# Moving the edge-mark row and next-column loads into the opening layernorm/projection phase, with a reordered VectorE loop there

A Trainium2 kernel in raw Bass, reviewed for correctness before it was run.

## The reference

~~~python
import numpy as np
import jax
import jax.numpy as jnp
def _softmax(x, axis=-1):
    return jax.nn.softmax(x, axis=axis)
def _gelu(x):
    return jax.nn.gelu(x, approximate=True)
def _silu(x):
    return jax.nn.silu(x)
def _sigmoid(x):
    return jax.nn.sigmoid(x)
def _layernorm(x, axis=-1, eps=1e-05):
    m = jnp.mean(x, axis=axis, keepdims=True)
    v = jnp.var(x, axis=axis, keepdims=True)
    return (x - m) / jnp.sqrt(v + eps)
def _scatter_add(tgt, idx, src, axis=0):
    return tgt.at[idx].add(src)
def _segment_sum(src, seg, n):
    return jax.ops.segment_sum(src, seg, n)
kernel_name = 'mk_gnn_preln_d2_gnn_r8_c8a63d'
def setup_inputs(seed: int=0):
    np.random.seed(seed)
    _w = jnp.asarray
    def _rec_inputs():
        import jax
        import jax.numpy as jnp
        _gk = jax.random.key(seed)
        x = -0.0003713 + 1 * jax.random.normal(jax.random.fold_in(_gk, 1), (12500, 128), jnp.float32)
        src = jax.random.randint(jax.random.fold_in(_gk, 2), (400000,), 0, 12500, jnp.int32)
        dst = jnp.minimum((12500 * jax.random.uniform(jax.random.fold_in(_gk, 3), (400000,)) ** 2.0).astype(jnp.int32), 99999)
        _o = jnp.argsort(dst, stable=True)
        src = src[_o]
        dst = dst[_o]
        edge_type_8 = jax.random.randint(jax.random.fold_in(_gk, 12), (400000,), 0, 8, jnp.int32)
        edge_weight = jax.random.uniform(jax.random.fold_in(_gk, 13), (400000,), jnp.float32, 0.0, 1)
        return (x, src, dst, edge_type_8, edge_weight)
    x, src, dst, edge_type_8, edge_weight = _rec_inputs()
    def _L0_gnn_setup():
        import jax, jax.numpy as jnp
        import numpy as np
        N = 12500
        E = 100000
        D = 128
        key = jax.random.key(seed)
        ks = jax.random.split(key, 12)
        s = lambda fan_in: 1.0 / np.sqrt(fan_in)
        return {'h': jax.random.normal(ks[0], (N, D), dtype=jnp.float32), 'w': jax.random.uniform(ks[1], (E,), dtype=jnp.float32), 'src': jax.random.randint(ks[2], (E,), 0, N, dtype=jnp.int32), 'dst': jax.random.randint(ks[3], (E,), 0, N, dtype=jnp.int32), 'W1': jax.random.uniform(ks[4], (2 * D + 1, D), jnp.float32, -s(2 * D + 1), s(2 * D + 1)), 'b1': jnp.zeros((D,), jnp.float32), 'W2': jax.random.uniform(ks[5], (D, D), jnp.float32, -s(D), s(D)), 'b2': jnp.zeros((D,), jnp.float32), 'U1': jax.random.uniform(ks[6], (2 * D, D), jnp.float32, -s(2 * D), s(2 * D)), 'c1': jnp.zeros((D,), jnp.float32), 'U2': jax.random.uniform(ks[7], (D, D), jnp.float32, -s(D), s(D)), 'c2': jnp.zeros((D,), jnp.float32)}
    _L0_gnn_all = _L0_gnn_setup()
    _L0_gnn_in = {k: v for k, v in _L0_gnn_all.items() if k in ('W1', 'b1', 'W2', 'b2', 'U1', 'c1', 'U2', 'c2')}
    del _L0_gnn_all
    def _L1_gnn_setup():
        import jax, jax.numpy as jnp
        import numpy as np
        N_NODES = 12500
        N_EDGES = 75000
        IN_FEAT = 128
        OUT_FEAT = 128
        NUM_RELS = 8
        NUM_BASES = 4
        key = jax.random.key(seed)
        ks = jax.random.split(key, 8)
        h = jax.random.normal(ks[0], (N_NODES, IN_FEAT), dtype=jnp.float32)
        weight = jax.random.normal(ks[1], (NUM_BASES, IN_FEAT, OUT_FEAT), dtype=jnp.float32) * (1.0 / np.sqrt(IN_FEAT))
        w_comp = jax.random.normal(ks[2], (NUM_RELS, NUM_BASES), dtype=jnp.float32) * (1.0 / np.sqrt(NUM_BASES))
        root_weight = jax.random.normal(ks[3], (IN_FEAT, OUT_FEAT), dtype=jnp.float32) * (1.0 / np.sqrt(IN_FEAT))
        bias = jnp.zeros((OUT_FEAT,), dtype=jnp.float32)
        src = jax.random.randint(ks[4], (N_EDGES,), 0, N_NODES, dtype=jnp.int32)
        dst = jax.random.randint(ks[5], (N_EDGES,), 0, N_NODES, dtype=jnp.int32)
        rel_type = jax.random.randint(ks[6], (N_EDGES,), 0, NUM_RELS, dtype=jnp.int32)
        return {'h': h, 'weight': weight, 'w_comp': w_comp, 'root_weight': root_weight, 'bias': bias, 'src': src, 'dst': dst, 'rel_type': rel_type}
    _L1_gnn_all = _L1_gnn_setup()
    _L1_gnn_in = {k: v for k, v in _L1_gnn_all.items() if k in ('weight', 'w_comp', 'root_weight', 'bias')}
    del _L1_gnn_all
    return {'x': x, 'src': src, 'dst': dst, 'edge_type_8': edge_type_8, 'edge_weight': edge_weight, 'L0_gnn_W1': _L0_gnn_in['W1'], 'L0_gnn_b1': _L0_gnn_in['b1'], 'L0_gnn_W2': _L0_gnn_in['W2'], 'L0_gnn_b2': _L0_gnn_in['b2'], 'L0_gnn_U1': _L0_gnn_in['U1'], 'L0_gnn_c1': _L0_gnn_in['c1'], 'L0_gnn_U2': _L0_gnn_in['U2'], 'L0_gnn_c2': _L0_gnn_in['c2'], 'L1_gnn_weight': _L1_gnn_in['weight'], 'L1_gnn_w_comp': _L1_gnn_in['w_comp'], 'L1_gnn_root_weight': _L1_gnn_in['root_weight'], 'L1_gnn_bias': _L1_gnn_in['bias']}
def reference(x, src, dst, edge_type_8, edge_weight, L0_gnn_W1, L0_gnn_b1, L0_gnn_W2, L0_gnn_b2, L0_gnn_U1, L0_gnn_c1, L0_gnn_U2, L0_gnn_c2, L1_gnn_weight, L1_gnn_w_comp, L1_gnn_root_weight, L1_gnn_bias):
    import jax
    import jax.numpy as jnp
    def _L0_gnn_ref(h, w, src, dst, W1, b1, W2, b2, U1, c1, U2, c2):
        import jax, jax.numpy as jnp
        import numpy as np
        N = 12500
        E = 100000
        D = 128
        n = h.shape[0]
        msg_in = jnp.concatenate([h[src], h[dst], w[:, None]], axis=1)
        msg = jax.nn.relu(msg_in @ W1 + b1) @ W2 + b2
        agg = jax.ops.segment_max(msg, dst, num_segments=n)
        deg = jax.ops.segment_sum(jnp.ones((dst.shape[0],), jnp.int32), dst, num_segments=n)
        agg = jnp.where((deg > 0)[:, None], agg, jnp.zeros((), h.dtype))
        upd_in = jnp.concatenate([h, agg], axis=1)
        return jax.nn.relu(upd_in @ U1 + c1) @ U2 + c2
    def _L1_gnn_ref(h, weight, w_comp, root_weight, bias, src, dst, rel_type):
        import jax, jax.numpy as jnp
        import numpy as np
        N_NODES = 12500
        N_EDGES = 75000
        IN_FEAT = 128
        OUT_FEAT = 128
        NUM_RELS = 8
        NUM_BASES = 4
        B, I, O = weight.shape
        R = w_comp.shape[0]
        W = (w_comp @ weight.reshape(B, I * O)).reshape(R, I, O)
        proj = jnp.einsum('ni,rio->nro', h, W)
        msg = proj[src, rel_type]
        agg = jax.ops.segment_sum(msg, dst, num_segments=h.shape[0])
        out = h @ root_weight + agg + bias
        return jax.nn.relu(out)
    h = jnp.maximum(_layernorm(x, axis=-1), 0.0)
    x = x + _L0_gnn_ref(h, edge_weight, src, dst, L0_gnn_W1, L0_gnn_b1, L0_gnn_W2, L0_gnn_b2, L0_gnn_U1, L0_gnn_c1, L0_gnn_U2, L0_gnn_c2)
    h = jnp.maximum(_layernorm(x, axis=-1), 0.0)
    x = x + _L1_gnn_ref(h, L1_gnn_weight, L1_gnn_w_comp, L1_gnn_root_weight, L1_gnn_bias, src, dst, edge_type_8)
    return x
_drawn_inputs = setup_inputs
def setup_inputs(seed=0):
    import zlib
    import numpy as np
    out = dict(_drawn_inputs(seed))
    spreads = {'L0_gnn_b1': (0.0, 0.8),
     'L0_gnn_b2': (0.0, 0.413),
     'L0_gnn_c1': (0.0, 0.1),
     'L0_gnn_c2': (0.0, 0.1),
     'L1_gnn_bias': (0.0, 0.539)}
    factors = {'edge_weight': 130.328, 'L0_gnn_W1': 3.807}
    for name, (base, spread) in spreads.items():
        noise = np.random.default_rng([zlib.crc32(name.encode()), seed]).standard_normal(out[name].shape)
        drawn = base * np.exp(spread * noise) if base else spread * noise
        out[name] = jnp.asarray(drawn.astype(out[name].dtype))
    for name, factor in factors.items():
        out[name] = (out[name] * factor).astype(out[name].dtype)
    return out
~~~

## The kernel before

This version passed the check below.

Parts that the change does not touch are left out, as marked.

~~~python
import concourse.bass as bass
from concourse import mybir
from contextlib import ExitStack
P = 128
GT = 4
GE = GT * P
GPI = 8
TPI = GT * GPI
PPI = GPI // 2
TURN = 2 * GPI
BATCH = 4
AHEAD = 12
HOT = 2
LOGW = 6
W = 1 << LOGW
GPL = 16
LEAD = 4
PPL = GPL // 2
QUAD = 2
BANKS = 4
OCT = 4
BEHIND = 11
# ... lines 23 to 27 left out
def gnn(nc, x, dst, first, last, src_cols, dst_cols, next_cols, type_cols, w, W1, b1, W2, b2, U1, c1, U2, c2,
        basis, comp_t, root, bias, out, n_real):
    fp32, bf16, i32 = mybir.dt.float32, mybir.dt.bfloat16, mybir.dt.int32
    ALU, ACT, AX = mybir.AluOpType, mybir.ActivationFunctionType, mybir.AxisListType
    NP, D = x.shape
    NT = NP // P
    ET = src_cols.shape[1]
    EP = ET * P
    ITERS = ET // TPI
    NGRP = ITERS * GPI
    NPAIR = NGRP // 2
    NB, _, _ = basis.shape
    NR = comp_t.shape[1]
    CH = 7
    NCH = NT // CH
    CW = CH * P
    CA = 4 * P
    MP = 112
    MG = NGRP // MP
    HALF = 2 * GE
    EPS = 1e-5
    LOW = 3.0e38
    FAR = 2.0 ** 20
    assert NT % (2 * CH) == 0 and 7 * MG * GE // 2 <= NP and NGRP % MP == 0 and D == P and ITERS >= 3 and NCH >= 8
    p_tab = nc.dram_tensor("p_tab", (NP, D), fp32).ap()
    q_tab = nc.dram_tensor("q_tab", (NP + W, D), fp32).ap()
    h2_tab = nc.dram_tensor("h2_tab", (NP, D), fp32).ap()
    marks = nc.dram_tensor("marks", (2, EP), bf16).ap()
    relc_tab = nc.dram_tensor("relc_tab", (P, ET), bf16).ap()
    p_rows = p_tab.rearrange("(t p) d -> p t d", p=P)
    q_rows = q_tab[0:NP, :].rearrange("(t p) d -> p t d", p=P)
    h2_rows = h2_tab.rearrange("(t p) d -> p t d", p=P)
    x_rows = x.rearrange("(t p) d -> p t d", p=P)
    out_rows = out.rearrange("(t p) d -> p t d", p=P)
    ctx = ExitStack()
    def sem(name):
        return ctx.enter_context(nc.semaphore(name))
    def tensors(stack, tag=""):
        def sb(name, shape, dt):
            return stack.enter_context(nc.sbuf_tensor(name + tag, shape, dt))
        def ps(name, shape):
            return stack.enter_context(nc.psum_tensor(name + tag, shape, fp32))
        return sb, ps
    def row(v):
        return v.rearrange("(a n) -> a n", a=1)
    def col(v):
        return v.rearrange("(n a) -> n a", a=1)
    def flat(v):
        return v.rearrange("p a d -> p (a d)")
    def pairs(eng, step, lead=1):
        for i in range(lead):
            for u in range(2):
                step(i, u)
        with eng.Fori(lead, NCH // 2 - 1) as i:
            for u in range(2):
                step(i, u)
        for u in range(2):
            step(NCH // 2 - 1, u)
    def sweep(eng, step):
        for s in range(TURN):
            step(0, s)
        with eng.Fori(1, NGRP // TURN - 1) as i:
            for s in range(TURN):
                step(i, s)
        for s in range(TURN):
            step(NGRP // TURN - 1, s)
    def marks_memory(work):
        n = MG * GE
        dI, pI = work[:, 0:n + 1].bitcast(i32), work[:, n:2 * n].bitcast(i32)
        b16 = work[:, 2 * n:2 * n + 3 * n // 2].bitcast(bf16)
        return dI, pI, b16[:, 0:n], b16[:, n:2 * n], b16[:, 2 * n:3 * n]
    def marks_sync(sp, m, base_b):
        dI, pI, cont, lowm, relb = m
        rows = dst[0:EP].rearrange("(p e) -> p e", p=MP)
        sp.dma_start(dI[0:MP, 1:MG * GE + 1], dst[1:EP + 1].rearrange("(p e) -> p e", p=MP)).then_inc(dst_loaded, 16)
        sp.dma_start(dI[0:MP, 0:1], rows[:, 0:1], allow_slow_non_contiguous=True).then_inc(prev_loaded, 16)
        sp.dma_start(base_b[:, :], first.partition_broadcast(P)).then_inc(base_loaded, 16)
    def marks_sync_store(sp, m, wide=False):
        dI, pI, cont, lowm, relb = m
        sp.wait_ge(mark_step, 4 if wide else 3)
        sp.dma_start(marks[0, :].rearrange("(p e) -> p e", p=MP), relb[0:MP, :]).then_inc(marks_stored, 16)
        sp.dma_start(marks[1, :].rearrange("(p e) -> p e", p=MP), lowm[0:MP, :]).then_inc(marks_stored, 16)
    def marks_sync_cols(sp, m):
        dI, pI, cont, lowm, relb = m
        sp.dma_start(dI[:, 0:ET], dst_cols).then_inc(cols_loaded, 16)
        sp.dma_start(pI[:, 0:ET], next_cols).then_inc(next_loaded, 16)
    def marks_sync_end(sp, relc):
        sp.wait_ge(cols_step, 2)
        sp.dma_start(relc_tab, relc).then_inc(relc_stored, 16)
        sp.wait_ge(marks_stored, 32)
        sp.wait_ge(relc_stored, 16)
    def marks_vector(dve, m, wide=False):
        dL = m[0][0:MP, :]
        cont, lowm, relb = (v[0:MP, :] for v in m[2:5])
        dI, pI = dL[:, 1:MG * GE + 1], dL[:, 0:MG * GE]
        g3 = lambda v: v.rearrange("p (g e) -> p g e", e=GE)
        base = g3(dI)[:, :, 0:1].to_broadcast([MP, MG, GE])
        dve.wait_ge(dst_loaded, 16)
        dve.wait_ge(prev_loaded, 16)
        nc.vector.tensor_tensor(cont, dI, pI, ALU.is_equal).then_inc(mark_step, 1)
        dve.wait_ge(mark_step, 1)
        nc.vector.tensor_scalar(lowm, cont, -1.0, LOW, ALU.add, ALU.mult).then_inc(mark_step, 1)
        dve.wait_ge(shift_set, 1)
        nc.vector.scalar_tensor_tensor(out=g3(relb), in0=g3(dI), scalar=shift[0:MP, 0:1], in1=base,
                                       op0=ALU.add, op1=ALU.subtract).then_inc(mark_step, 1)
        if wide:
            dve.wait_ge(mark_step, 2)
            last = g3(dI)[:, :, GE - 1:GE].to_broadcast([MP, MG, GE])
            nc.vector.tensor_tensor(g3(cont), g3(dI), last, ALU.not_equal).then_inc(wide_step, 1)
            dve.wait_ge(wide_step, 1)
            nc.vector.tensor_scalar(cont, cont, FAR, W - 0.5, ALU.mult, ALU.add).then_inc(wide_step, 1)
            dve.wait_ge(wide_step, 2)
            dve.wait_ge(mark_step, 3)
            nc.vector.tensor_tensor(relb, relb, cont, ALU.min).then_inc(mark_step, 1)
    def marks_vector_places(dve, m, base_b, relc):
        dcol, ncol = m[0][:, 0:ET], m[1][:, 0:ET]
        islast = m[2][:, 0:ET]
        g3 = lambda v: v.rearrange("p (g t) -> p g t", t=GT)
        dve.wait_ge(cols_loaded, 16)
        dve.wait_ge(next_loaded, 16)
        dve.wait_ge(base_loaded, 16)
        nc.vector.tensor_tensor(islast, dcol, ncol, ALU.not_equal).then_inc(cols_step, 1)
        nc.vector.scalar_tensor_tensor(out=g3(relc), in0=g3(dcol), scalar=shift[:, 0:1],
                                       in1=base_b[:, :].unsqueeze(2).to_broadcast([P, NGRP, GT]),
                                       op0=ALU.add, op1=ALU.subtract).then_inc(cols_step, 1)
    def marks_vector_lasts(dve, m, relc, relL):
        dve.wait_ge(cols_step, 2)
        nc.vector.scalar_tensor_tensor(out=relL[:, :], in0=relc, scalar=1.0, in1=m[2][:, 0:ET],
                                       op0=ALU.add, op1=ALU.mult).then_inc(cols_step, 1)
        dve.wait_ge(cols_step, 3)
        nc.vector.tensor_scalar(relL[:, :], relL[:, :], -1.0, None, ALU.add).then_inc(cols_step, 1)
        dve.wait_ge(cols_step, 4)
    with ctx:
        keep, _ = tensors(ctx)
        aggT = keep("aggT", [P, NP + W], fp32)
        ident = keep("ident", [P, P], fp32)
        idx0 = keep("idx0", [P, ET], i32)
        win = keep("win", [1, NGRP], i32)
        lane = keep("lane", [P, W], fp32)
        pidx = keep("pidx", [P, 1], fp32)
        shift = keep("shift", [P, 1], fp32)
        npass = keep("npass", [1, 1], i32)
        work = aggT
        dst_loaded = sem("dst_loaded")
        prev_loaded = sem("prev_loaded")
        base_loaded = sem("base_loaded")
        cols_loaded = sem("cols_loaded")
        next_loaded = sem("next_loaded")
        mark_step = sem("mark_step")
        cols_step = sem("cols_step")
        marks_stored = sem("marks_stored")
        relc_stored = sem("relc_stored")
        shift_set = sem("shift_set")
        wide_step = sem("wide_step")
        mark_sems = [dst_loaded, prev_loaded, base_loaded, cols_loaded, next_loaded, mark_step, cols_step,
                     marks_stored, relc_stored, shift_set, wide_step]
        hT = keep("hT", [P, NT * P], fp32)
        estack = ctx.enter_context(ExitStack())
        ekeep, _ = tensors(estack)
        relL = ekeep("relL", [P, ET], bf16)
        with ExitStack() as ph:
            sb, ps = tensors(ph)
            FIRST = 6
            xa = sb("xa0", [P, NT, D], fp32)
            w1a = sb("w1a", [P, D], fp32)
            stat = sb("stat", [P, 2, CH, 6], fp32)
            mv = sb("mv", [P, 2, CH, 2], fp32)
            std = sb("std", [P, 2, CH], fp32)
            rstd = sb("rstd", [P, 2, CH], fp32)
            nmr = sb("nmr", [P, 2, CH], fp32)
            epsc = sb("epsc", [P, 1], fp32)
            hn = sb("hn", [P, 2, CH, D], fp32)
            pr = sb("pr", [P, 2, CW], fp32)
            psH = ps("psH", [P, 2, 1024])
            psP = ps("psP0", [P, 2, 1024])
            x_loaded = [sem(f"x_loaded{n}") for n in range(NCH)]
            w1_loaded = sem("w1_loaded")
            idx_loaded = sem("idx_loaded")
            win_loaded = sem("win_loaded")
            ident_zeroed = sem("ident_zeroed")
            ident_ready = sem("ident_ready")
            eps_ready = sem("eps_ready")
            stats_done = sem("stats_done")
            moments_done = sem("moments_done")
            std_done = sem("std_done")
            rstd_done = sem("rstd_done")
            scaled = sem("scaled")
            normed = sem("normed")
            h_transposed = sem("h_transposed")
            h_kept = sem("h_kept")
            p_done = sem("p_done")
            p_copied = sem("p_copied")
            p_stored = [sem(f"p_stored{n}") for n in range(2)]
            with nc.Block() as block:
                @block.sync
                def _(sp):
                    def load(k):
                        sp.dma_start(xa[:, k * CH:(k + 1) * CH, :], x_rows[:, k * CH:(k + 1) * CH, :]).then_inc(x_loaded[k], 16)
                    load(0)
                    sp.dma_start(w1a[:, :], W1[0:D, :]).then_inc(w1_loaded, 16)
                    for k in range(1, FIRST):
                        load(k)
                    sp.dma_start(win[:, :], row(first)).then_inc(win_loaded, 16)
                    for k in range(NCH):
                        if k + FIRST < NCH:
                            load(k + FIRST)
                        if k + FIRST == NCH:
                            sp.dma_start(idx0[:, :], src_cols).then_inc(idx_loaded, 16)
                        sp.wait_ge(p_copied, k + 1)
                        sp.dma_start(p_rows[:, k * CH:(k + 1) * CH, :],
                                     pr[:, k % 2, :].rearrange("p (t d) -> p t d", t=CH)).then_inc(p_stored[k % 2], 16)
                    sp.wait_ge(idx_loaded, 16)
                    sp.wait_ge(win_loaded, 16)
                    for u in range(2):
                        sp.wait_ge(p_stored[u], 16 * (NCH // 2))
                @block.gpsimd
                def _(pool):
                    pool.memset(ident[:, :], 0.0).then_inc(ident_zeroed, 1)
                    pool.wait_ge(ident_zeroed, 1)
                    pool.affine_select(out=ident[:, :], in_=ident[:, :], compare_op=ALU.not_equal, fill=1.0,
                                       base=0, pattern=[[-1, P]], channel_multiplier=1).then_inc(ident_ready, 1)
                    pool.iota(lane[:, :], pattern=[[1, W]], base=0, channel_multiplier=0,
                              allow_small_or_imprecise_dtypes=True)
                    pool.iota(pidx[:, :], pattern=[[0, 1]], base=0, channel_multiplier=1,
                              allow_small_or_imprecise_dtypes=True)
                    pool.memset(shift[:, :], 0.0).then_inc(shift_set, 1)
                @block.scalar
                def _(act):
                    act.wait_ge(eps_ready, 1)
                    def deviation(k):
                        act.wait_ge(moments_done, k + 1)
                        nc.scalar.activation(std[:, k % 2, :], mv[:, k % 2, :, 1], ACT.Sqrt, bias=epsc[:, 0:1], scale=1.0).then_inc(std_done, 1)
                    def norm(k):
                        act.wait_ge(scaled, k + 1)
                        if k >= 2:
                            act.wait_ge(h_transposed, k - 1)
                        for t in range(CH):
                            ins = nc.scalar.activation(hn[:, k % 2, t, :], xa[:, k * CH + t, :], ACT.Relu,
                                                       bias=nmr[:, k % 2, t:t + 1], scale=rstd[:, k % 2, t:t + 1])
                        ins.then_inc(normed, 1)
                    def keep(k):
                        act.wait_ge(h_transposed, k + 1)
                        nc.scalar.activation(hT[:, k * CW:(k + 1) * CW], psH[:, k % 2, 0:CW], ACT.Copy).then_inc(h_kept, 1)
                    deviation(0)
                    for k in range(NCH):
                        if k + 1 < NCH:
                            deviation(k + 1)
                        norm(k)
                        if k >= 1:
                            keep(k - 1)
                    keep(NCH - 1)
                @block.tensor
                def _(pe):
                    pe.wait_ge(ident_ready, 1)
                    pe.wait_ge(w1_loaded, 16)
# ... lines 283 to 286 left out
                        for t in range(CH):
                            ins = nc.tensor.transpose(psH[:, k % 2, t * P:(t + 1) * P], hn[:, k % 2, t, :], ident[:, :])
                        ins.then_inc(h_transposed, 1)
                    def project(k):
                        pe.wait_ge(h_kept, k + 1)
                        if k >= 2:
                            pe.wait_ge(p_copied, k - 1)
                        for t in range(CH):
                            a = k * CW + t * P
                            ins = nc.tensor.matmul(psP[:, k % 2, t * P:(t + 1) * P], hT[:, a:a + P], w1a[:, :], start=True, stop=True)
                        ins.then_inc(p_done, 1)
                    for k in range(NCH):
                        turn(k)
                        if k >= 1:
                            project(k - 1)
                    project(NCH - 1)
                @block.vector
                def _(dve):
                    nc.vector.memset(epsc[:, :], EPS).then_inc(eps_ready, 1)
                    def moments(k):
                        dve.wait_ge(x_loaded[k], 16)
                        for t in range(CH):
                            ins = nc.vector.bn_stats(stat[:, k % 2, t, :], xa[:, k * CH + t, :])
                        ins.then_inc(stats_done, 1)
                        dve.wait_ge(stats_done, k + 1)
                        for t in range(CH):
                            ins = nc.vector.bn_aggr(mv[:, k % 2, t, :], stat[:, k % 2, t, :])
                        ins.then_inc(moments_done, 1)
                    def scale(k):
                        dve.wait_ge(std_done, k + 1)
                        if k >= 2:
                            dve.wait_ge(normed, k - 1)
                        nc.vector.reciprocal(rstd[:, k % 2, :], std[:, k % 2, :]).then_inc(rstd_done, 1)
                        dve.wait_ge(rstd_done, k + 1)
                        dve.wait_ge(moments_done, k + 1)
                        nc.vector.scalar_tensor_tensor(out=nmr[:, k % 2, :], in0=mv[:, k % 2, :, 0], scalar=-1.0, in1=rstd[:, k % 2, :],
                                                       op0=ALU.mult, op1=ALU.mult).then_inc(scaled, 1)
                    def copy(k):
                        dve.wait_ge(p_done, k + 1)
                        if k >= 2:
                            dve.wait_ge(p_stored[k % 2], 16 * (k // 2))
                        nc.vector.tensor_copy(pr[:, k % 2, :], psP[:, k % 2, 0:CW]).then_inc(p_copied, 1)
                    moments(0)
                    moments(1)
                    for k in range(NCH):
                        scale(k)
                        if k >= 2:
                            copy(k - 2)
                        if k + 2 < NCH:
                            moments(k + 2)
                    copy(NCH - 2)
                    copy(NCH - 1)
        consts_loaded = sem("consts_loaded")
        w1c_loaded = sem("w1c_loaded")
        agg_zeroed = sem("agg_zeroed")
        idx_ready = sem("idx_ready")
        gathered = [sem(f"gathered{n}") for n in range(GPI)]
        places_loaded = [sem(f"places_loaded{n}") for n in range(GPI // 2)]
        masks_loaded = [sem(f"masks_loaded{n}") for n in range(GPI // 2)]
        rows_loaded = [sem(f"rows_loaded{n}") for n in range(GPI // 2)]
        onehot_ready = sem("onehot_ready")
        z_done = sem("z_done")
        relu_done = sem("relu_done")
        msg_done = sem("msg_done")
        scanned = sem("scanned")
        back_done = sem("back_done")
        picks_ready = sem("picks_ready")
        picked = sem("picked")
        added = sem("added")
        tail_loaded = sem("tail_loaded")
        place_ready = sem("place_ready")
        w1b_loaded = sem("w1b_loaded")
        pad_zeroed = sem("pad_zeroed")
        pad_stored = sem("pad_stored")
        lasts_loaded = sem("lasts_loaded")
        q_done = sem("q_done")
        q_copied = sem("q_copied")
        q_stored = [sem(f"q_stored{n}") for n in range(2)]
        pass_step = sem("pass_step")
        edge_sems = [tail_loaded, place_ready, consts_loaded, w1c_loaded, agg_zeroed, idx_ready, *gathered, *rows_loaded, *places_loaded,
                     *masks_loaded, onehot_ready, z_done, relu_done, msg_done, scanned, back_done,
                     picks_ready, picked, added]
        def clear(sems):
            with nc.Block() as block:
                @block.gpsimd
                def _(pool):
                    pool.dma_reset()
                    for s in sems:
                        pool.sem_clear(s)
        def max_edges(tag, again, wide=False):
            WQ = W + wide
            with ExitStack() as ph:
                sb, ps = tensors(ph, tag)
                G = sb("G", [P, GPI, GT, D], fp32)
                Qw = sb("Qw", [WQ + 1, GPI, D], fp32)
                oh = sb("oh", [WQ + 1, GPI, GE], fp32)
                Z = sb("Z", [P, 2, GE], fp32)
                R = sb("R", [P, 2, GE], fp32)
                O = sb("O", [P, 2, GE], fp32)
                E = sb("E", [P, 2, GT, W], fp32)
                pl = sb("pl", [WQ, GPI // 2, HALF], bf16)
                mk = sb("mk", [P, GPI // 2, HALF], bf16)
                idxs = sb("idxs", [P, TURN, GT], i32)
                assert NGRP % TURN == 0
                w2 = sb("w2", [P, D], fp32)
                b1c = sb("b1c", [P, 1], fp32)
                b2b = sb("b2b", [P, D], fp32)
                place = sb("place", [P, 1], fp32)
                if wide:
                    tail = sb("tail", [1, NGRP], i32)
                psZ = ps("psZ", [P, 2, GE])
                psM = ps("psM", [P, 2, GE])
                psB = ps("psB", [P, 2, GE])
                psE = ps("psE", [P, 2, GE])
                opening = not again and not wide
                if opening:
                    w1b = sb("w1b", [P, D], fp32)
                    zrow = sb("zrow", [W, D], fp32)
                    relc = sb("relc", [P, ET], bf16)
                    base_b = sb("base_b", [P, NGRP], i32)
                    ends = sb("ends", [1, NGRP], i32)
                    m = marks_memory(work[:, :])
                    qrow = [flat(Z[:, :, :])[:, 0:CW], flat(O[:, :, :])[:, 0:CW]]
                    psQ = [flat(psM[:, :, :]), flat(psB[:, :, :])]
                with nc.Block() as block:
                    @block.sync
                    def _(sp):
                        if opening:
                            sp.dma_start(w1b[:, :], W1[D:2 * D, :]).then_inc(w1b_loaded, 16)
                            marks_sync(sp, m, base_b)
                            sp.dma_start(ends[:, :], row(last)).then_inc(lasts_loaded, 16)
                            marks_sync_store(sp, m)
                            marks_sync_cols(sp, m)
                            sp.wait_ge(pad_zeroed, 1)
                            sp.dma_start(q_tab[NP:NP + W, :], zrow[:, :]).then_inc(pad_stored, 16)
                        for s in range(GPI):
                            sp.dma_start(Qw[WQ:WQ + 1, s, :], W1[2 * D:2 * D + 1, :]).then_inc(w1c_loaded, 16)
                        sp.dma_start(w2[:, :], W2).then_inc(consts_loaded, 16)
                        sp.dma_start(b1c[:, :], col(b1)).then_inc(consts_loaded, 16)
                        sp.dma_start(b2b[:, :], b2.partition_broadcast(P)).then_inc(consts_loaded, 16)
                        if wide:
                            sp.dma_start(tail[:, :], row(last)).then_inc(tail_loaded, 16)
                            sp.wait_ge(tail_loaded, 16)
                        if opening:
                            for u in range(2):
                                sp.wait_ge(q_stored[u], 16 * (NCH // 2))
                            sp.wait_ge(pad_stored, 16)
                            sp.wait_ge(marks_stored, 32)
                        def step(i, s):
                            k, r = TURN * i + s, s % GPI
                            if there(k - GPI):
                                sp.wait_ge(z_done, k - GPI + 1 + (s % 2 == 0))
                            sp.nop(nofuse=True)
                            r0 = sp.value_load(win[0:1, bass.ds(k, 1)], min_val=0, max_val=NP)
                            sp.dma_start(Qw[0:W, r, :], q_tab[bass.ds(r0, W), :]).then_inc(rows_loaded[r // 2], 16)
                            if wide:
                                r1 = sp.value_load(tail[0:1, bass.ds(k, 1)], min_val=0, max_val=NP)
                                sp.dma_start(Qw[W:WQ, r, :], q_tab[bass.ds(r1, 1), :]).then_inc(rows_loaded[r // 2], 16)
                            if s % 2 == 0:
                                h = r // 2
                                sp.dma_start(oh[WQ:WQ + 1, r:r + 2, :].rearrange("p a e -> p (a e)"),
                                             row(w)[:, bass.ds(k * GE, HALF)]).then_inc(rows_loaded[h], 16)
                                if there(k - GPI):
                                    sp.wait_ge(scanned, k - GPI + 3)
                                    sp.nop(nofuse=True)
                                sp.dma_start(pl[:, h, :], marks[0, bass.ds(k * GE, HALF)].partition_broadcast(WQ)
                                             ).then_inc(places_loaded[h], 16)
                                sp.dma_start(mk[:, h, :], marks[1, bass.ds(k * GE, HALF)].partition_broadcast(P)
                                             ).then_inc(masks_loaded[h], 16)
                        sweep(sp, step)
                        if opening:
                            marks_sync_end(sp, relc[:, :])
                    @block.gpsimd
                    def _(pool):
                        if opening:
                            pool.memset(zrow[:, :], 0.0).then_inc(pad_zeroed, 1)
# ... lines 463 to 552 left out
                    def _(dve):
# ... lines 554 to 597 left out
                        if opening:
                            marks_vector(dve, m)
                            marks_vector_places(dve, m, base_b, relc[:, :])
                            marks_vector_lasts(dve, m, relc[:, :], relL)
                            dve.wait_ge(marks_stored, 32)
# ... lines 603 to 609 left out
                            nc.vector.tensor_scalar(npass[0:1, 0:1], npass[0:1, 0:1], 1.0, None, ALU.add).then_inc(pass_step, 1)
                            dve.wait_ge(pass_step, 4)
                        if not again:
                            nc.vector.memset(aggT[:, 0:NP + W], 0.0).then_inc(agg_zeroed, 1)
                        dve.wait_ge(place_ready, 1)
                        for s in range(HOT):
                            onehot(0, s)
                        dve.wait_ge(consts_loaded, 48)
                        if not again:
                            dve.wait_ge(agg_zeroed, 1)
                        def step(i, s):
                            k = TURN * i + s
                            if not (isinstance(k, int) and k + HOT >= NGRP):
                                onehot(i + (s + HOT) // TURN, (s + HOT) % TURN)
                            if s % BATCH == 0 and not (isinstance(k, int) and k + AHEAD >= NGRP):
                                indices(i + (s + AHEAD) // TURN, (s + AHEAD) % TURN)
                            if there(k - 1):
                                scan(i - (s == 0), (s + TURN - 1) % TURN)
                            if there(k - 2):
                                picks(k - 2, s % 2)
                            if there(k - 3):
                                add(k - 3, (s + 1) % 2)
                        sweep(dve, step)
                        scan(NGRP // TURN - 1, TURN - 1)
                        picks(NGRP - 2, 0)
                        add(NGRP - 3, 1)
                        picks(NGRP - 1, 1)
                        add(NGRP - 2, 0)
                        add(NGRP - 1, 1)
        win_moved = sem("win_moved")
        def move_windows(tag, relL=None, wide=False):
            with ExitStack() as ph:
                sb, _ = tensors(ph, tag)
                if relL is None:
                    spare = hT
                    relL = sb("relLm", [P, ET], bf16)
                else:
                    spare = sb("spare", [P, 7 * MG * GE // 2], fp32)
                relc = sb("relcm", [P, ET], bf16)
                base_b = sb("basem", [P, NGRP], i32)
                m = marks_memory(spare[:, :])
                with nc.Block() as block:
                    @block.sync
                    def _(sp):
                        marks_sync(sp, m, base_b)
                        marks_sync_store(sp, m, wide)
                        marks_sync_cols(sp, m)
                        marks_sync_end(sp, relc[:, :])
                    @block.vector
                    def _(dve):
                        step = 0 if wide else W
                        nc.vector.tensor_scalar(win[0:1, :], win[0:1, :], float(step), float(NP), ALU.add, ALU.min).then_inc(win_moved, 1)
                        nc.vector.tensor_scalar(shift[:, :], shift[:, :], -float(step), None, ALU.add).then_inc(shift_set, 1)
                        marks_vector(dve, m, wide)
                        marks_vector_places(dve, m, base_b, relc[:, :])
                        marks_vector_lasts(dve, m, relc[:, :], relL)
        def enter():
            for eng in (nc.sync, nc.gpsimd, nc.tensor, nc.scalar, nc.vector):
                eng.nop(nofuse=True)
        def passes():
            return nc.values_load(npass[0:1, 0:1], min_val=1, max_val=NP // W + 1)
        max_edges("", False)
        more = passes()
        with nc.If(more > 1):
            enter()
            clear(mark_sems + edge_sems)
            move_windows("_w", relL, True)
            max_edges("_w", False, True)
            with nc.Fori(1, more):
                clear(mark_sems + edge_sems)
                move_windows("_a", relL)
                max_edges("_a", True)
        nc.end_ifs()
        estack.close()
        xkeep, _ = tensors(ctx)
        xa = xkeep("xa", [P, NT, D], fp32)
        with ExitStack() as ph:
            sb, ps = tensors(ph)
            u1 = sb("u1", [P, 2, D], fp32)
            u2 = sb("u2", [P, D], fp32)
            rootw = sb("rootw", [P, D], fp32)
            c1c = sb("c1c", [P, 1], fp32)
            biasc = sb("biasc", [P, 1], fp32)
            c2b = sb("c2b", [P, D], fp32)
            epsd = sb("epsd", [P, 1], fp32)
            y1 = sb("y1", [P, CW], fp32)
            hn2 = sb("hn2", [P, 2, CH, D], fp32)
            hs2 = sb("hs2", [P, CW], fp32)
            hr2 = sb("hr2", [P, 2, CW], fp32)
            sq2 = sb("sq2", [P, CW], fp32)
            xsum2 = sb("xsum2", [P, CH], fp32)
            xvar2 = sb("xvar2", [P, CH], fp32)
            std2 = sb("std2", [P, CH], fp32)
# ... lines 703 to 729 left out
            loads = [(u1[:, 0, :], U1[0:D, :]), (u1[:, 1, :], U1[D:2 * D, :]), (u2[:, :], U2), (rootw[:, :], root),
                     (c1c[:, :], col(c1)), (biasc[:, :], col(bias)), (c2b[:, :], c2.partition_broadcast(P))]
            with nc.Block() as block:
                @block.sync
# ... lines 734 to 889 left out
        def sum_edges(tag):
            with ExitStack() as ph:
                sb, ps = tensors(ph, tag)
                L1I = NGRP // GPL
                GN, SN = GPL * GT * D, 2 * 2 * GT * NB * W
                NOCT = NPAIR // OCT
                assert NGRP % GPL == 0 and L1I >= 3 and GN + SN <= NT * P
                G = hT[:, 0:GN].rearrange("p (s j d) -> p s j d", s=GPL, j=GT)
                S = [hT[:, GN:GN + SN].rearrange("p (c t b w) -> p c t b w", c=2, t=2 * GT, b=NB),
# ... lines 899 to 910 left out
                V = sb("V", [P, NB, D], fp32)
# ... lines 912 to 916 left out
                A = sb("A", [P, 2, NB, OCT, 2 * W], fp32)
# ... lines 918 to 927 left out
                with nc.Block() as block:
                    @block.sync
                    def _(sp):
                        sp.dma_start(V[:, :, :], basis.rearrange("b i o -> i b o")).then_inc(l1_consts, 16)
                        for b in range(NB):
                            sp.dma_start(compb[:, b, :], comp_t[b, :].partition_broadcast(P)).then_inc(l1_consts, 16)
                        def step(i, q):
                            if q % OCT == 0:
# ... lines 936 to 1075 left out
        with nc.If(more > 1):
            enter()
            clear(mark_sems)
            with nc.Block() as block:
                @block.sync
                def _(sp):
                    sp.dma_start(win[:, :], row(first)).then_inc(win_reset, 16)
                @block.vector
                def _(dve):
# ... lines 1085 to 1142 left out
_INS = ['x', 'dst', 'first', 'last', 'src_cols', 'dst_cols', 'next_cols', 'type_cols', 'w', 'W1', 'b1', 'W2', 'b2', 'U1', 'c1',
        'U2', 'c2', 'basis', 'comp_t', 'root', 'bias']
def kernel(x, src, dst, edge_type_8, edge_weight, L0_gnn_W1, L0_gnn_b1, L0_gnn_W2, L0_gnn_b2, L0_gnn_U1, L0_gnn_c1,
# ... lines 1146 to 1160 left out
    ins = {
        'x': np.pad(x, ((0, n_pad - n), (0, 0))), 'dst': np.pad(dst_pad, (1, 0), constant_values=-1),
        'first': dst_pad[::GE], 'last': dst_pad[GE - 1::GE], 'src_cols': columns(padded(src, 0)), 'dst_cols': columns(dst_pad),
        'next_cols': columns(np.pad(dst_pad, (0, 1), constant_values=-1)[1:]), 'type_cols': columns(padded(kind, 0)),
        'w': padded(w, 0),
        'W1': L0_gnn_W1, 'b1': L0_gnn_b1, 'W2': L0_gnn_W2, 'b2': L0_gnn_b2, 'U1': L0_gnn_U1, 'c1': L0_gnn_c1,
# ... lines 1167 to 1170 left out
    for name in _INS:
        a = np.ascontiguousarray(ins[name])
        arrays[f"in_{name}"] = a
        args.append(nc.dram_tensor(f"in_{name}", a.shape, mybir.dt.from_np(a.dtype), kind="ExternalInput").ap())
    args.append(nc.dram_tensor("out_x", (n_pad, d), mybir.dt.float32, kind="ExternalOutput").ap())
# ... lines 1176 to 1179 left out
~~~

## The change

The edge phase opened by waiting for the sorted destination rows and next-destination columns. These loads now go out on the sync queue near the end of the layernorm/projection phase, into `aggT`, which is idle until the edge phase. The next-column view moves by one element, so that it shares no column with the row view and can be loaded before the row marks are computed. In the first phase VectorE also computes the moments of chunk k+2 before it copies out chunk k-2, so that ScalarE's input is ready sooner.

~~~diff
--- before.py
+++ after.py
@@ -95,23 +95,27 @@
         n = MG * GE
         dI, pI = work[:, 0:n + 1].bitcast(i32), work[:, n:2 * n].bitcast(i32)
         b16 = work[:, 2 * n:2 * n + 3 * n // 2].bitcast(bf16)
         return dI, pI, b16[:, 0:n], b16[:, n:2 * n], b16[:, 2 * n:3 * n]
-    def marks_sync(sp, m, base_b):
+    def marks_sync_rows(sp, m):
         dI, pI, cont, lowm, relb = m
         rows = dst[0:EP].rearrange("(p e) -> p e", p=MP)
         sp.dma_start(dI[0:MP, 1:MG * GE + 1], dst[1:EP + 1].rearrange("(p e) -> p e", p=MP)).then_inc(dst_loaded, 16)
         sp.dma_start(dI[0:MP, 0:1], rows[:, 0:1], allow_slow_non_contiguous=True).then_inc(prev_loaded, 16)
+    def marks_sync(sp, m, base_b):
+        marks_sync_rows(sp, m)
         sp.dma_start(base_b[:, :], first.partition_broadcast(P)).then_inc(base_loaded, 16)
     def marks_sync_store(sp, m, wide=False):
         dI, pI, cont, lowm, relb = m
         sp.wait_ge(mark_step, 4 if wide else 3)
         sp.dma_start(marks[0, :].rearrange("(p e) -> p e", p=MP), relb[0:MP, :]).then_inc(marks_stored, 16)
         sp.dma_start(marks[1, :].rearrange("(p e) -> p e", p=MP), lowm[0:MP, :]).then_inc(marks_stored, 16)
+    def marks_sync_next(sp, m):
+        dI, pI, cont, lowm, relb = m
+        sp.dma_start(pI[:, 1:ET + 1], next_cols).then_inc(next_loaded, 16)
     def marks_sync_cols(sp, m):
         dI, pI, cont, lowm, relb = m
         sp.dma_start(dI[:, 0:ET], dst_cols).then_inc(cols_loaded, 16)
-        sp.dma_start(pI[:, 0:ET], next_cols).then_inc(next_loaded, 16)
     def marks_sync_end(sp, relc):
         sp.wait_ge(cols_step, 2)
         sp.dma_start(relc_tab, relc).then_inc(relc_stored, 16)
         sp.wait_ge(marks_stored, 32)
@@ -139,9 +143,9 @@
             dve.wait_ge(wide_step, 2)
             dve.wait_ge(mark_step, 3)
             nc.vector.tensor_tensor(relb, relb, cont, ALU.min).then_inc(mark_step, 1)
     def marks_vector_places(dve, m, base_b, relc):
-        dcol, ncol = m[0][:, 0:ET], m[1][:, 0:ET]
+        dcol, ncol = m[0][:, 0:ET], m[1][:, 1:ET + 1]
         islast = m[2][:, 0:ET]
         g3 = lambda v: v.rearrange("p (g t) -> p g t", t=GT)
         dve.wait_ge(cols_loaded, 16)
         dve.wait_ge(next_loaded, 16)
@@ -232,8 +236,10 @@
                         if k + FIRST < NCH:
                             load(k + FIRST)
                         if k + FIRST == NCH:
                             sp.dma_start(idx0[:, :], src_cols).then_inc(idx_loaded, 16)
+                            marks_sync_rows(sp, marks_memory(work[:, :]))
+                            marks_sync_next(sp, marks_memory(work[:, :]))
                         sp.wait_ge(p_copied, k + 1)
                         sp.dma_start(p_rows[:, k * CH:(k + 1) * CH, :],
                                      pr[:, k % 2, :].rearrange("p (t d) -> p t d", t=CH)).then_inc(p_stored[k % 2], 16)
                     sp.wait_ge(idx_loaded, 16)
@@ -329,12 +335,12 @@
                     moments(0)
                     moments(1)
                     for k in range(NCH):
                         scale(k)
+                        if k + 2 < NCH:
+                            moments(k + 2)
                         if k >= 2:
                             copy(k - 2)
-                        if k + 2 < NCH:
-                            moments(k + 2)
                     copy(NCH - 2)
                     copy(NCH - 1)
         consts_loaded = sem("consts_loaded")
         w1c_loaded = sem("w1c_loaded")
@@ -412,9 +418,9 @@
                     @block.sync
                     def _(sp):
                         if opening:
                             sp.dma_start(w1b[:, :], W1[D:2 * D, :]).then_inc(w1b_loaded, 16)
-                            marks_sync(sp, m, base_b)
+                            sp.dma_start(base_b[:, :], first.partition_broadcast(P)).then_inc(base_loaded, 16)
                             sp.dma_start(ends[:, :], row(last)).then_inc(lasts_loaded, 16)
                             marks_sync_store(sp, m)
                             marks_sync_cols(sp, m)
                             sp.wait_ge(pad_zeroed, 1)
@@ -652,8 +658,9 @@
                     @block.sync
                     def _(sp):
                         marks_sync(sp, m, base_b)
                         marks_sync_store(sp, m, wide)
+                        marks_sync_next(sp, m)
                         marks_sync_cols(sp, m)
                         marks_sync_end(sp, relc[:, :])
                     @block.vector
                     def _(dve):
~~~

## The check

The check is the build for the chip, then a run in the instruction-level simulator with its race detector on. The run must end, and the outputs must be finite and agree with the reference within bounds. The ways it can end:

A. it passes
B. a data race: two accesses to the same memory (SBUF, PSUM or DRAM) that nothing orders, a PSUM bank conflict among them
C. a semaphore race: a wait that different increments can meet, or an increment or clear that is not ordered with a wait and can change what the wait sees
D. deadlock or hang: instructions wait on each other for ever, whether the build finds the cycle, the simulator stops, or the run times out
E. NaN or inf turns up in an output or on the way
F. wrong values: finite, but they differ from the reference by more than the check allows
G. a read of memory that was never written or still holds another tile's data, or an access out of bounds
H. the build refuses the kernel: no space, an operand or instruction that the hardware rules do not allow, or a check of the builder such as low-precision accumulation
I. the chip stops the program with an error

## The review, before the run

Sizes: 400000 edges give NGRP = 784, MG = 7, n = MG*GE = 3584, ET = 3136, NT = 98, NCH = 14.

**Scratch layout (the riskiest part).**
- `dI` is `work[:, 0:n + 1]` and `pI` is `work[:, n:2 * n]`, so they share column 3584.
- The row load `dI[0:MP, 1:MG * GE + 1]` writes columns 1..3584. With the old `pI[:, 0:ET]`, an early next-column load would overwrite that shared column before VectorE reads it.
- The new `pI[:, 1:ET + 1]` covers columns 3585..6720, clear of `dI` and below the bf16 marks at 7168. 3137 ≤ 3584, so it stays in bounds.
- The reader moved too: `ncol` is `m[1][:, 1:ET + 1]`.

Apart from the moved loads, the visible code there never uses `aggT`. Outside the marks work, its first other writer is the `aggT` memset in `max_edges`. VectorE issues that after its marks work and `dve.wait_ge(marks_stored, 32)`, by which point it has also waited on all the loads.

**Loads crossing the block boundary.** SP does not wait for them in the first block, but every reader does. `marks_vector` waits `dst_loaded` and `prev_loaded`; `marks_vector_places` waits `next_loaded`. These semaphores live in `ctx`, and `shift_set` already crosses the same boundary. Each gets one increment of 16 against a wait of 16.

**Overwrite of `dI` by `dst_cols`.** `marks_sync_cols` still follows `sp.wait_ge(mark_step, 3)`. That step follows VectorE's waits on both row loads and its reads of them, so write-after-write and write-after-read are ordered. `islast` reuses `cont` only after `cols_loaded`, which is behind the same wait.

**Later passes.** `move_windows` calls `marks_sync` (rows plus base), store, `marks_sync_next`, cols. Every semaphore is incremented as before. `clear(mark_sems + edge_sems)` comes after all these loads were waited for. With `spare = hT`, the width 7n/2 = 12544 equals NT*P.

**VectorE reorder, hazards.**
- `moments(k+2)` overwrites `stat` and `mv` slot k%2. `scale(k)` has just waited `moments_done` k+1, so the old `stat` reads are done. It also waited `std_done` k+1, so ScalarE's read of `mv` is done.
- `scale(k)`'s own read of `mv` precedes `bn_aggr(k+2)` on the same queue, with a `stats_done` wait between. Trips k = 0 and 1 already ran in this order with no copy between.
- `std` slot reuse: `deviation(k+2)` waits `moments(k+2)`, which still follows the reciprocal in `scale(k)`.
- `rstd` and `nmr` are guarded by `normed` k-1. `psP` and `pr` keep their `p_copied` and `p_stored` guards. `psH` and `psP` occupy four banks each, and moments touch no PSUM.

**VectorE reorder, deadlock.**
- `moments(k+2)` waits only `x_loaded[k+2]` and its own stats. For k+2 ≥ 6, SP issues that load in trip k-4 after `p_copied` reaches k-4, meaning `copy(k-5)`. VectorE finished `copy(k-3)` before this point, so there are two chunks of slack.
- `copy(k-2)` needs `project(k-2)`, which needs `norm(k-1)` and `keep(k-2)`. Those need `scale(k-1)` and `moments(k)`, already issued. No cycle.
- The loop has the same copies and moments as before, so the final counts of 14 are unchanged.

**SP placement.** `k + FIRST == NCH` holds exactly once, at k = 8, so the early loads go out once.

**Uninitialised reads.** Row marks read partitions 0..111 only, all loaded. The column step reads 128 partitions of `dI[:, 0:ET]` and `pI[:, 1:ET + 1]`, all loaded.

**Numerics and build.** The arithmetic is unchanged, there are no new tensors, and the one-column offset is 4-byte aligned.

Least trust: the early writes into `aggT`, since an omitted line could use that buffer or call `marks_sync_cols` expecting the next-column load. Both visible callers were updated consistently.

Chances: A 93%, B 3%, C 0.5%, D 1%, E 0.5%, F 1%, G 0.5%, H 0.4%, I 0.1%.
Forecast: A

## The result

The version passed the check. It also gave the right result on a Trainium2 chip.

## An earlier try

An earlier version of this change failed with a data race:

~~~text
RaceCondition: Single-core race (core 0)
WRITE(aggT) without proper synchronization with prior op WRITE(aggT) that updates dst_loaded to 16, but this WRITE only waited on dst_loaded >= 0. Both are SDMA packets (numbered per (queue, engine) ring, over the whole run, in the order their producers registered them): prior is packets on HWDGE queue of SP (qSPDynamicHW) engines 0,1,2,3,4,5,6,7,8,9,10,11,12,13,14,15 (#25 on engine 0); current is packets on HWDGE queue of SP (qSPDynamicHW) engines 0,1,2,3,4,5,6,7,8,9,10,11,12,13,14,15 (#27 on engine 0): the two DMAs spray these bytes over their engines differently (or the simulator does not k [cut]
Prior Instruction I-85 :  SP DMACopy out=[dt.int32@aggT_set+1:[[12608, 112], [1, 3584]]] in=[dt.int32@in_dst_set+1:[[3584, 112], [1, 3584]]] queue=qSPDynamicHW mode=Copy oob_is_err=True cce_op=AluOpType.bypass single_packet=False ant_dge_precooked=True  update:S[dst_loaded]+=16
[cut]
~~~

From that version to this one:

~~~diff
--- before.py
+++ after.py
@@ -105,19 +105,19 @@
         marks_sync_rows(sp, m)
         sp.dma_start(base_b[:, :], first.partition_broadcast(P)).then_inc(base_loaded, 16)
     def marks_sync_store(sp, m, wide=False):
         dI, pI, cont, lowm, relb = m
         sp.wait_ge(mark_step, 4 if wide else 3)
         sp.dma_start(marks[0, :].rearrange("(p e) -> p e", p=MP), relb[0:MP, :]).then_inc(marks_stored, 16)
         sp.dma_start(marks[1, :].rearrange("(p e) -> p e", p=MP), lowm[0:MP, :]).then_inc(marks_stored, 16)
     def marks_sync_next(sp, m):
         dI, pI, cont, lowm, relb = m
-        sp.dma_start(pI[:, 0:ET], next_cols).then_inc(next_loaded, 16)
+        sp.dma_start(pI[:, 1:ET + 1], next_cols).then_inc(next_loaded, 16)
     def marks_sync_cols(sp, m):
         dI, pI, cont, lowm, relb = m
         sp.dma_start(dI[:, 0:ET], dst_cols).then_inc(cols_loaded, 16)
     def marks_sync_end(sp, relc):
         sp.wait_ge(cols_step, 2)
         sp.dma_start(relc_tab, relc).then_inc(relc_stored, 16)
         sp.wait_ge(marks_stored, 32)
         sp.wait_ge(relc_stored, 16)
     def marks_vector(dve, m, wide=False):
@@ -138,19 +138,19 @@
             dve.wait_ge(mark_step, 2)
             last = g3(dI)[:, :, GE - 1:GE].to_broadcast([MP, MG, GE])
             nc.vector.tensor_tensor(g3(cont), g3(dI), last, ALU.not_equal).then_inc(wide_step, 1)
             dve.wait_ge(wide_step, 1)
             nc.vector.tensor_scalar(cont, cont, FAR, W - 0.5, ALU.mult, ALU.add).then_inc(wide_step, 1)
             dve.wait_ge(wide_step, 2)
             dve.wait_ge(mark_step, 3)
             nc.vector.tensor_tensor(relb, relb, cont, ALU.min).then_inc(mark_step, 1)
     def marks_vector_places(dve, m, base_b, relc):
-        dcol, ncol = m[0][:, 0:ET], m[1][:, 0:ET]
+        dcol, ncol = m[0][:, 0:ET], m[1][:, 1:ET + 1]
         islast = m[2][:, 0:ET]
         g3 = lambda v: v.rearrange("p (g t) -> p g t", t=GT)
         dve.wait_ge(cols_loaded, 16)
         dve.wait_ge(next_loaded, 16)
         dve.wait_ge(base_loaded, 16)
         nc.vector.tensor_tensor(islast, dcol, ncol, ALU.not_equal).then_inc(cols_step, 1)
         nc.vector.scalar_tensor_tensor(out=g3(relc), in0=g3(dcol), scalar=shift[:, 0:1],
                                        in1=base_b[:, :].unsqueeze(2).to_broadcast([P, NGRP, GT]),
                                        op0=ALU.add, op1=ALU.subtract).then_inc(cols_step, 1)
~~~

## Which parts matter

Each of these was run through the same check:

- the change without its part at lines 113 to 113 (from `sp.dma_start(pI[:, 0:ET], next_cols).then_inc(next_loaded, 16)`) of the kernel before: failed with a data race ("RaceCondition: Single-core race (core 0) / READ(aggT) without proper synchronization with prior op WRITE(aggT) that updates next_loaded to 32, but this READ only waited on next_loaded >= 16. The prior op is SDMA packets on HWDGE queue of SP (qSPDynamicHW) engines 0,1,2,3,4,5,6,7,8,9,10,11,12,13,14,15 (#40 on engine 0). / Prior Instruction I-924 :  SP DMACopy out=[dt.int32@aggT_set+3584:[[12608, 128], [1, 3136]]] in=[dt.int32@in_next_cols_set:[[3136, 128], [1, 3136]]] queue=qSPDynamicHW mode=Copy oob_is_err=True cce_op=AluOpType.bypass single_packet=False")
- the change without its part at lines 416 to 656 (from `marks_sync(sp, m, base_b)`) of the kernel before: failed with a data race ("RaceCondition: Single-core race (core 0) / READ(aggT) without proper synchronization with prior op WRITE(aggT) that updates dst_loaded to 32, but this READ only waited on dst_loaded >= 16. The prior op is SDMA packets on HWDGE queue of SP (qSPDynamicHW) engines 0,1,2,3,4,5,6,7,8,9,10,11,12,13,14,15 (#35 on engine 0). / Prior Instruction I-918 :  SP DMACopy out=[dt.int32@aggT_set+1:[[12608, 112], [1, 3584]]] in=[dt.int32@in_dst_set+1:[[3584, 112], [1, 3584]]] queue=qSPDynamicHW mode=Copy oob_is_err=True cce_op=AluOpType.bypass single_packet=False ant_dge_")

## Why

**The shared column.** With NGRP = 784, n is 7 × 512 = 3584 and ET is 784 × 4 = 3136. `dI` is `work[:, 0:n + 1]` and `pI` is `work[:, n:2 * n]`, so both hold column 3584. The row load `dI[0:MP, 1:MG * GE + 1]` fills columns 1 to 3584.

A next-column load into `pI[:, 0:ET]` also writes column 3584. In the kernel before, that load came after `sp.wait_ge(mark_step, 4 if wide else 3)`, when VectorE had finished with the row view, so the overlap was harmless.

Once the load goes out behind the row load with no wait between, nothing orders the two writes. The earlier try decides this: its prior write is `aggT_set+1:[[12608, 112], [1, 3584]]`, which is the row load, and the later DMA "only waited on dst_loaded >= 0". Issue from one SP queue did not count as order.

The version above loads `pI[:, 1:ET + 1]`, columns 3585 to 6720. That is clear of the row view and below the bf16 marks, which start at 7168. The reader moved with it: `ncol` is `m[1][:, 1:ET + 1]`. Moving only one of the two would shift the comparison in `islast` by one column (not run).

**One load for one wait.** `next_loaded` and `dst_loaded` are each waited at 16 in the opening pass, so each must get exactly one load there. Two runs show the cost of a second one.
- With the old load kept in `marks_sync_cols`, the read "only waited on next_loaded >= 16" while a later write raised the semaphore to 32. The wait was met by the early load.
- With the parts at lines 416 to 656 left out, the opening still called `marks_sync`. The rows were then loaded twice, and `dst_loaded` failed in the same way.

**Rows against destination columns.** `dI[:, 0:ET]` still overwrites the row view. `marks_sync_store` comes first with `sp.wait_ge(mark_step, 4 if wide else 3)`. In the opening VectorE reaches 3 only after waiting on both row loads and finishing all three mark instructions.

**Crossing the block boundary.** The first block ends without SP waiting for the new loads. Their target is `aggT`, kept in `ctx`, so its space is not given to another tensor. The readers wait for the semaphores in the next block. The memset of `aggT` follows the marks work and `dve.wait_ge(marks_stored, 32)`.

**The VectorE order.** `moments(k + 2)` reuses slot k%2 of `stat` and `mv`. `scale(k)` has by then waited `moments_done` and `std_done` at k + 1, so `bn_aggr` of chunk k and ScalarE's read of the variance are done. `scale(k)`'s own read of `mv` comes earlier on the same engine, with a `stats_done` wait between. Trips 0 and 1 had no copy between `scale` and `moments` in the kernel before either.

For k + 2 of at least 7, the load needs `copy(k - 5)`, and VectorE has already issued `copy(k - 3)`. The loads of chunks 0 to 6 wait for no copy.

**Not settled.** No run isolates the VectorE reorder, so its safety rests on the reading above and the overall pass. Nothing shown says whether the check took the `more > 1` branch, so the new call in `move_windows` may be untested. The omitted lines could touch `aggT`, but the pass speaks against a conflict on the path that ran. Whether the change gained any time is not shown.

## On a chip

A simulator pass covers one run's inputs and the path that ran, and leaves open how the DMAs finish on silicon. The Trainium skill's page "DMA: Bandwidth & Descriptors" says that DMAs on the same engine or queue are not ordered, and that only the full completion count shows that the data has landed. The code waits for the full 16 on each moved load, and the version gave the right result on a Trainium2 chip.

## The review in hindsight

The forecast was right. The deciding step was the first one, "so they share column 3584", followed by the remark that "an early next-column load would overwrite that shared column before VectorE reads it". The earlier try failed on exactly that overlap. The simulator reported it as one DMA write against another, one step before the VectorE read that the review had in mind; the memory and the cure are the same.

The count "Each gets one increment of 16 against a wait of 16" was the second step that mattered. Both runs with a part left out broke that equality and failed. Checking `move_windows` as well as the opening was also needed, since `marks_sync_cols` lost a load that both callers relied on.

All three failures shown are in `aggT`, the buffer named as least trusted, though in the two runs with a part left out the racing write was the second, later load and not the early one. The VectorE reorder was argued from `std_done`, `moments_done` and the already existing order in trips 0 and 1; no run tests that part alone. A small slip is the bound "For k+2 ≥ 6": the load of chunk 6 goes out in SP's first trip and needs no copy, so the argument starts at 7. The conclusion stands.

## What to carry to other kernels

When a DMA is moved earlier, compare its byte range with those of the other views of the same scratch: a one-column overlap that an old wait made harmless can become a race. Two DMA writes from one queue are not ordered by their issue, so give them disjoint bytes, or have the issuing engine wait for the first one's full completion count, or for a later step of an engine that has waited for it, before it issues the second. When a load moves out of a helper, recount increments against waits at every caller, because a leftover second load lets the first one satisfy the wait.
